# A change to a kernel

A Trainium2 kernel in Tile for eight cores. Each change is traced through the code before it is run; then its result is given, and at the end why.

## The inputs

From the reference program:

~~~python
kernel_name = 'mk_xattn_ffn_d1_seqx_r4_966a7a'
~~~

The reference program's inputs, by name, type and shape, before any split over the cores:

~~~text
x: bfloat16 [4, 512, 512]
ctx_512: bfloat16 [4, 512, 128]
L0_xattn_W: bfloat16 [1, 256]
L0_xattn_b: bfloat16 [1]
L0_ffn_gate_w: bfloat16 [16, 512]
L0_ffn_expert_gate_up: bfloat16 [16, 704, 512]
L0_ffn_expert_down: bfloat16 [16, 512, 352]
L0_ffn_shared_gate_up: bfloat16 [2816, 512]
L0_ffn_shared_down: bfloat16 [512, 1408]
L0_ffn_shared_gate_vec: bfloat16 [1, 512]
~~~

## The kernel

This version passes the check below.

~~~python
import numpy as np
import ml_dtypes
import concourse.bass as bass
from concourse import mybir
BF = mybir.dt.bfloat16
F32 = mybir.dt.float32
ALU = mybir.AluOpType
ACT = mybir.ActivationFunctionType
P = 128
H = 512
KT = 4
E = 16
I = 352
SI = 1408
C = 96
NT = 2
SHARD = ("core_a", "core_b", "hbm")
G8 = [list(range(8))]
def input_shard_spec():
    return {
        "x": (("core_a", "core_b"), "hbm", None),
        "ctx_512": (("core_a", "core_b"), None, None),
        "L0_ffn_expert_gate_up": (SHARD, None, None),
        "L0_ffn_expert_down": (SHARD, None, None),
    }
C1 = 64
C2 = 32
def _consts():
    p = np.arange(P)
    ident = np.eye(P)
    upper = (p[:, None] < p[None, :]).astype(np.float32)
    iota = np.broadcast_to(np.concatenate([np.arange(1, 65), -np.arange(33, 97)])[None, :], (P, P))
    sel = np.zeros((P, 4, P))
    for a in range(2):
        for m in range(P):
            r = m // 16
            sel[2 * r + a, a, m] = 1
            sel[16 + 2 * r + a, 2 + a, m] = 1
    cb = np.concatenate([upper, iota, sel.reshape(P, 4 * P)], axis=1)
    cf = np.zeros((P, 9), np.float32)
    for j in range(4):
        cf[:, j] = 16 * j + (p % 16) + 1
        cf[:, 4 + j] = -(16 * (j + 2) + (p % 16) + 1)
    cf[:, 8] = -0.5
    return ident.astype(ml_dtypes.bfloat16), cb.astype(ml_dtypes.bfloat16), cf
def kernel(tc, ins, outs):
    nc = tc.nc
    x, ctx = ins["x"], ins["ctx_512"]
    W, b = ins["L0_xattn_W"], ins["L0_xattn_b"]
    gate_w, egu, edn = ins["L0_ffn_gate_w"], ins["L0_ffn_expert_gate_up"], ins["L0_ffn_expert_down"]
    sgu, sdn, svec = ins["L0_ffn_shared_gate_up"], ins["L0_ffn_shared_down"], ins["L0_ffn_shared_gate_vec"]
    id_np, cb_np, cf_np = _consts()
    id_d = nc.inline_tensor(id_np, name="ident")
    cb_d = nc.inline_tensor(cb_np, name="cbf")
    cf_d = nc.inline_tensor(cf_np, name="cf32")
    with (
        tc.sbuf_pool(name="one", bufs=1) as one,
        tc.sbuf_pool(name="wk", bufs=3) as wk,
        tc.psum_pool(name="ps", bufs=1) as ps,
    ):
        def psum(tag, bufs, dtype=F32):
            return ps.tile([P, 512 if dtype == F32 else 1024], dtype, tag=tag, bufs=bufs, name=tag)
        def gu(dtype=F32):
            return psum("gu", 4, dtype)
        def dn(dtype=F32):
            return psum("dn", 2, dtype)
        x_t = [one.tile([P, H], BF, name=f"x{t}") for t in range(NT)]
        cx = one.tile([P, 4, P], BF, name="cx")
        cxo = one.tile([P, 2, P], BF, name="cxo")
        ident = one.tile([P, P], BF, name="ident")
        cb = one.tile([P, cb_np.shape[1]], BF, name="cb")
        cf = one.tile([P, 9], F32, name="cf")
        wij = one.tile([P, 2], BF, name="wij")
        bt = one.tile([P, 1], BF, name="bt")
        gw = one.tile([E + 1, H], BF, name="gw")
        zero = one.tile([P, 512], BF, name="zero")
        nc.vector.memset(zero[:], 0.0)
        nc.scalar.dma_start(out=cx[:], in_=ctx[0].rearrange("(n p) d -> p n d", p=P))
        nc.sync.dma_start(out=ident[:], in_=id_d[:, :])
        nc.scalar.dma_start(out=gw[:E], in_=gate_w[:, :])
        nc.sync.dma_start(out=x_t[0][:], in_=x[0, 0:P, :])
        nc.scalar.dma_start(out=gw[E:E + 1], in_=svec[:, :])
        nc.sync.dma_start(out=x_t[1][:], in_=x[0, P:2 * P, :])
        with nc.allow_non_contiguous_dma(reason="tiny column loads"):
            nc.gpsimd.dma_start(out=wij[:], in_=W[0].rearrange("(n p) -> p n", p=P))
            nc.gpsimd.dma_start(out=bt[:], in_=b[:].unsqueeze(0).to_broadcast([P, 1]))
        nc.gpsimd.dma_start(out=cf[:], in_=cf_d[:, :])
        pid = nc.sync.partition_id()
        half = pid % 2
        nc.sync.dma_start(
            out=cxo[:], in_=ctx[0, bass.ds(half * 256, 256), :].rearrange("(n p) d -> p n d", p=P)
        )
        nc.gpsimd.dma_start(out=cb[:], in_=cb_d[:, :])
        upper = cb[:, 0:128]
        iota = cb[:, 128:256]
        sel = cb[:, 256:768].rearrange("p (n m) -> p n m", n=4)
        ones = one.tile([P, P], BF, name="ones")
        nc.gpsimd.memset(ones[:], 1.0)
        id32 = one.tile([P, P], F32, name="id32")
        nc.gpsimd.tensor_copy(out=id32[:], in_=ident[:])
        def warm(n):
            for _ in range(n):
                d = gu()
                nc.tensor.matmul(d[:], lhsT=zero[:, :P], rhs=zero[:], start=True, stop=True)
        warm(7)
        sguT = one.tile([P, KT, 2 * SI], BF, name="sguT")
        sdnT = one.tile([P, SI // P, H], BF, name="sdnT")
        for lo, hi in ((0, 256), (256, 768), (768, 1408)):
            for o in (0, SI):
                nc.sync.dma_start_transpose(out=sguT[:, :, o + lo:o + hi], in_=sgu[o + lo:o + hi, :])
        eguT = [one.tile([P, KT, 2 * I], BF, name=f"eguT{a}") for a in range(2)]
        ednT = [one.tile([P, 3, H], BF, name=f"ednT{a}") for a in range(2)]
        nc.sync.dma_start_transpose(out=sdnT[:], in_=sdn[:, :])
        for a in range(2):
            nc.sync.dma_start_transpose(out=eguT[a][:], in_=egu[a])
        edn_r = [one.tile([P, 4, I], BF, name=f"ednr{a}") for a in range(2)]
        for a in range(2):
            nc.sync.dma_start(out=edn_r[a][:], in_=edn[a].rearrange("(n p) i -> p n i", p=P))
        def stats(src, eps, nm):
            st = wk.tile([P, 6], F32, name=nm + "st")
            nc.vector.bn_stats(out=st[:], in_=src)
            mv = one.tile([P, 2], F32, name=nm + "mv")
            nc.vector.bn_aggr(out=mv[:], in_=st[:])
            ve = wk.tile([P, 1], F32, name=nm + "ve")
            nc.vector.tensor_scalar(out=ve[:], in0=mv[:, 1:2], scalar1=eps, scalar2=None, op0=ALU.add)
            rstd = one.tile([P, 1], F32, name=nm + "rs")
            nc.gpsimd.tensor_tensor(out=rstd[:], in0=ve[:], in1=cf[:, 8:9], op=ALU.pow)
            return mv, rstd
        m1 = [stats(x_t[t][:], 1e-5, f"a{t}") for t in range(NT)]
        cxT = one.tile([P, 4, P], BF, name="cxT")
        cxoT = one.tile([P, 2, P], BF, name="cxoT")
        wjb = one.tile([P, P], BF, name="wjb")
        nc.gpsimd.tensor_copy(out=wjb[:], in_=wij[:, 1:2].to_broadcast([P, P]))
        hb = one.tile([P, 1], F32, name="hb")
        nc.gpsimd.tensor_scalar(out=hb[:], in0=bt[:], scalar1=0.5, scalar2=None, op0=ALU.mult)
        tp = gu(BF)
        for n in range(4):
            nc.tensor.transpose(tp[:, n * P:(n + 1) * P], cx[:, n, :], ident[:])
        nc.vector.tensor_copy(out=cxT[:], in_=tp[:, :512].rearrange("p (n m) -> p n m", n=4))
        sj = psum("sc", 2)
        nc.tensor.matmul(sj[:], lhsT=wjb[:], rhs=cxT[:].rearrange("p n m -> p (n m)"), start=True, stop=True)
        tp = gu(BF)
        for n in range(2):
            nc.tensor.transpose(tp[:, n * P:(n + 1) * P], cxo[:, n, :], ident[:])
        nc.scalar.copy(out=cxoT[:], in_=tp[:, :256].rearrange("p (n m) -> p n m", n=2))
        sip = dn()
        sib = one.tile([P, NT], F32, name="sib")
        for t in range(NT):
            nc.tensor.matmul(sip[:, t:t + 1], lhsT=cxoT[:, t, :], rhs=wij[:, 0:1], start=True, stop=True)
        nc.scalar.activation(out=sib[:], in_=sip[:, 0:NT], func=ACT.Identity, bias=hb[:], scale=0.5)
        z, th = [], []
        for t in range(NT):
            h_ = wk.tile([P, H], F32, name="th", bufs=2)
            nc.scalar.activation(out=h_[:], in_=sj[:], func=ACT.Tanh, bias=sib[:, t:t + 1], scale=0.5)
            th.append(h_)
        sas = []
        for t in range(NT):
            sa = wk.tile([P, 1], F32, name="sa")
            nc.vector.tensor_scalar(
                out=sa[:], in0=m1[t][1][:], scalar1=0.4 / 0.3, scalar2=1.0 / 0.3, op0=ALU.mult, op1=ALU.add
            )
            sas.append(sa)
        gwT = one.tile([P, KT, E + 1], BF, name="gwT")
        gwc = one.tile([P, KT, E + 1], F32, name="gwc")
        tp = gu(BF)
        for k in range(KT):
            nc.tensor.transpose(tp[:, k * 32:k * 32 + E + 1], gw[:, k * P:(k + 1) * P], ident[:E + 1, :E + 1])
        nc.vector.tensor_copy(out=gwT[:], in_=tp[:, :128].rearrange("p (k e) -> p k e", k=KT)[:, :, :E + 1])
        gs = dn()
        for k in range(KT):
            nc.tensor.matmul(gs[:, :E + 1], lhsT=ones[:], rhs=gwT[:, k, :], start=(k == 0), stop=(k == KT - 1))
        nc.vector.scalar_tensor_tensor(
            out=gwc[:], in0=gs[:, :E + 1].unsqueeze(1).to_broadcast([P, KT, E + 1]), scalar=-1.0 / H,
            in1=gwT[:], op0=ALU.mult, op1=ALU.add,
        )
        warm(3)
        for t in range(NT):
            zt = one.tile([P, H], F32, name=f"z{t}")
            nc.vector.scalar_tensor_tensor(
                out=zt[:], in0=x_t[t][:], scalar=sas[t][:], in1=th[t][:], op0=ALU.mult, op1=ALU.add
            )
            z.append(zt)
        mask = [one.tile([P, E], BF, name=f"mask{t}") for t in range(NT)]
        pw = [one.tile([P, 2 * E], BF, name=f"pw{t}") for t in range(NT)]
        gat = [one.tile([P, E, C1], BF, name=f"gat{t}") for t in range(NT)]
        ls_, mx_, m2 = [], [], []
        for t in range(NT):
            m2.append(stats(z[t][:], 1e-5 / 0.09, f"b{t}"))
        for t in range(NT):
            tp = gu()
            for k in range(KT):
                nc.tensor.transpose(tp[:, k * P:(k + 1) * P], z[t][:, k * P:(k + 1) * P], id32[:])
            zT = wk.tile([P, KT, P], F32, name="zT", bufs=2)
            nc.scalar.copy(out=zT[:], in_=tp[:].rearrange("p (k m) -> p k m", k=KT))
            lg = dn()
            for k in range(KT):
                nc.tensor.matmul(
                    lg[:, :E + 1], lhsT=zT[:, k, :], rhs=gwc[:, k, :], start=(k == 0), stop=(k == KT - 1)
                )
            ls = wk.tile([P, E + 1], F32, name="ls")
            nc.vector.tensor_copy(out=ls[:], in_=lg[:, :E + 1])
            mx = wk.tile([P, 8], F32, name="mx")
            nc.vector.max(out=mx[:], in_=ls[:, :E])
            nc.vector.tensor_scalar(out=mask[t][:], in0=ls[:, :E], scalar1=mx[:, 3:4], scalar2=None, op0=ALU.is_ge)
            pp = dn()
            nc.tensor.matmul(pp[:, :E], lhsT=upper, rhs=mask[t][:], start=True, stop=True)
            nc.vector.scalar_tensor_tensor(
                out=pw[t][:, 0:E], in0=pp[:, :E], scalar=float(-C if t else 1), in1=mask[t][:], op0=ALU.add, op1=ALU.mult
            )
            ls_.append(ls)
            mx_.append(mx)
            for q in range(2):
                nc.vector.tensor_tensor(
                    out=gat[t][:, 8 * q:8 * q + 8, :],
                    in0=iota[:, t * C1:(t + 1) * C1].unsqueeze(1).to_broadcast([P, 8, C1]),
                    in1=pw[t][:, 8 * q:8 * q + 8].unsqueeze(2).to_broadcast([P, 8, C1]), op=ALU.is_equal,
                )
        hh, hT = [], one.tile([P, KT, NT * P], BF, name="hT")
        for t in range(NT):
            mv, rstd = m2[t]
            nb = wk.tile([P, 1], F32, name="nb")
            nc.vector.tensor_scalar(out=nb[:], in0=mv[:, 0:1], scalar1=rstd[:], scalar2=-1.0, op0=ALU.mult, op1=ALU.mult)
            h_ = one.tile([P, H], BF, name=f"hh{t}")
            nc.scalar.activation(out=h_[:], in_=z[t][:], func=ACT.Identity, bias=nb[:], scale=rstd[:])
            hh.append(h_)
            tp = gu(BF)
            for k in range(KT):
                nc.tensor.transpose(tp[:, k * P:(k + 1) * P], h_[:, k * P:(k + 1) * P], ident[:])
            cp = nc.scalar.copy if t else nc.vector.tensor_copy
            cp(out=hT[:, :, t * P:(t + 1) * P], in_=tp[:, :512].rearrange("p (k m) -> p k m", k=KT))
        gsig = one.tile([P, NT], F32, name="gsig")
        x1 = []
        for t in range(NT):
            mv, rstd = m2[t]
            nm = wk.tile([P, 1], F32, name="nm")
            nc.vector.tensor_scalar(out=nm[:], in0=mx_[t][:, 0:1], scalar1=rstd[:], scalar2=-1.0, op0=ALU.mult, op1=ALU.mult)
            ex = wk.tile([P, E], F32, name="ex")
            nc.scalar.activation(out=ex[:], in_=ls_[t][:, :E], func=ACT.Exp, bias=nm[:], scale=rstd[:])
            sg = wk.tile([P, 1], F32, name="sg")
            hr = wk.tile([P, 1], F32, name="hr")
            nc.vector.tensor_scalar(out=hr[:], in0=rstd[:], scalar1=0.5, scalar2=None, op0=ALU.mult)
            nc.scalar.activation(out=sg[:], in_=ls_[t][:, E:E + 1], func=ACT.Tanh, scale=hr[:])
            nc.vector.tensor_scalar(out=gsig[:, t:t + 1], in0=sg[:], scalar1=0.5, scalar2=0.5, op0=ALU.mult, op1=ALU.add)
            em = wk.tile([P, E], F32, name="em")
            es = wk.tile([P, 1], F32, name="es")
            nc.vector.scalar_tensor_tensor(
                out=em[:], in0=ex[:], scalar=1.0, in1=mask[t][:], op0=ALU.mult, op1=ALU.mult, accum_out=es[:]
            )
            rs = wk.tile([P, 1], F32, name="rs")
            nc.vector.reciprocal(out=rs[:], in_=es[:])
            nc.vector.tensor_scalar(out=pw[t][:, E:2 * E], in0=em[:], scalar1=rs[:], scalar2=None, op0=ALU.mult)
            sb_ = wk.tile([P, 1], F32, name="sb")
            nc.vector.tensor_scalar(
                out=sb_[:], in0=m1[t][0][:, 0:1], scalar1=m1[t][1][:], scalar2=-0.4, op0=ALU.mult, op1=ALU.mult
            )
            nc.vector.tensor_scalar(out=sb_[:], in0=sb_[:], scalar1=0.3, scalar2=None, op0=ALU.add)
            x1t = one.tile([P, H], F32, name=f"x1{t}")
            nc.gpsimd.tensor_scalar(out=x1t[:], in0=z[t][:], scalar1=0.3, scalar2=sb_[:], op0=ALU.mult, op1=ALU.add)
            x1.append(x1t)
        send1 = one.tile([P, 8, KT, 2 * C1], BF, name="send1")
        send2 = one.tile([P, 8, KT, 2 * C2], BF, name="send2")
        recv1 = one.tile([P, 8, KT, 2, C1], BF, name="recv1")
        recv2 = one.tile([P, 8, KT, 2, C2], BF, name="recv2")
        for q in range(2):
            for k in range(KT):
                pt = psum("sc", 2)
                nc.tensor.matmul(
                    pt[:], lhsT=hh[0][:, k * P:(k + 1) * P],
                    rhs=gat[0][:, 8 * q:8 * q + 8, :].rearrange("p e c -> p (e c)"), start=True, stop=False,
                )
                nc.tensor.matmul(
                    pt[:].rearrange("p (e c) -> p e c", e=8)[:, :, C2:C1], lhsT=hh[1][:, k * P:(k + 1) * P],
                    rhs=gat[1][:, 8 * q:8 * q + 8, 0:C2], start=False, stop=True,
                )
                cp = nc.vector.tensor_copy if k % 2 else nc.scalar.copy
                cp(out=send1[:, 4 * q:4 * q + 4, k, :], in_=pt[:].rearrange("p (s f) -> p s f", s=4))
        for k in range(KT):
            pt = psum("sc", 2)
            nc.tensor.matmul(
                pt[:], lhsT=hh[1][:, k * P:(k + 1) * P], rhs=gat[1][:, :, C2:C1], start=True, stop=True,
            )
            cp = nc.vector.tensor_copy if k % 2 else nc.scalar.copy
            cp(out=send2[:, :, k, :], in_=pt[:].rearrange("p (s f) -> p s f", s=8))
        pwT = one.tile([2 * E, NT * P], BF, name="pwT")
        tp = dn(BF)
        for t in range(NT):
            nc.tensor.transpose(tp[:2 * E, t * P:(t + 1) * P], pw[t][:], ident[:])
        nc.scalar.copy(out=pwT[:], in_=tp[:2 * E, :NT * P])
        sct = []
        for a in range(2):
            pb = dn()
            nc.tensor.matmul(pb[:, :256], lhsT=sel[:2 * E, a, :], rhs=pwT[:], start=True, stop=True)
            nc.tensor.matmul(pb[:, 256:512], lhsT=sel[:2 * E, 2 + a, :], rhs=pwT[:], start=True, stop=True)
            pbs = one.tile([P, 512], BF, name=f"pbs{a}")
            nc.scalar.copy(out=pbs[:], in_=pb[:])
            s = one.tile([P, NT, 4, P], BF, name=f"sct{a}")
            for t in range(NT):
                for j in range(4):
                    nc.vector.scalar_tensor_tensor(
                        out=s[:, t, j], in0=pbs[:, t * P:(t + 1) * P], scalar=cf[:, 4 * t + j:4 * t + j + 1],
                        in1=pbs[:, 256 + t * P:256 + (t + 1) * P], op0=ALU.is_equal, op1=ALU.mult,
                    )
            sct.append(s)
        shm = one.tile([P, SI // P, 256], BF, name="shm")
        for i in range(SI // P):
            pg, pu = gu(), gu()
            for ptile, off in ((pg, 0), (pu, SI)):
                for k in range(KT):
                    nc.tensor.matmul(
                        ptile[:, :256], lhsT=sguT[:, k, off + i * P:off + (i + 1) * P], rhs=hT[:, k, :],
                        start=(k == 0), stop=(k == KT - 1),
                    )
            sg = wk.tile([P, 256], BF, name="sgs")
            nc.scalar.activation(out=sg[:], in_=pg[:, :256], func=ACT.Silu)
            nc.vector.tensor_tensor(out=shm[:, i, :], in0=pu[:, :256], in1=sg[:], op=ALU.mult)
        def shared_down(t):
            pd = dn()
            for i in range(SI // P):
                nc.tensor.matmul(
                    pd[:], lhsT=shm[:, i, t * P:(t + 1) * P], rhs=sdnT[:, i, :],
                    start=(i == 0), stop=(i == SI // P - 1),
                )
            nc.vector.scalar_tensor_tensor(
                out=x1[t][:], in0=pd[:], scalar=gsig[:, t:t + 1], in1=x1[t][:], op0=ALU.mult, op1=ALU.add
            )
        shared_down(0)
        for a in range(2):
            for i in range(3):
                w = 96 if i == 2 else P
                tp = dn(BF)
                for m in range(4):
                    nc.tensor.transpose(tp[:w, m * P:(m + 1) * P], edn_r[a][:, m, i * P:i * P + w], ident[:])
                cp = nc.vector.tensor_copy if i % 2 else nc.scalar.copy
                cp(out=ednT[a][:w, i, :], in_=tp[:w, :512])
        yR = [[one.tile([P, nj * H], BF, name=f"yR{p}{a}") for a in range(2)] for p, nj in enumerate((4, 2))]
        allo = [one.tile([P, 8, H], BF, name="allo0"), one.tile([P, 2, 8, 256], BF, name="allo1")]
        fin = [one.tile([P, H], BF, name=f"fin{t}") for t in range(NT)]
        o = outs[0][:, :, :].flatten_outer_dims().rearrange("(r t p) f -> t p r f", r=8, t=NT)
        with tc.collective(
            replica_groups=G8,
            shared_outs=[recv1[:], recv2[:], *(yR[p][a][:] for p in range(2) for a in range(2)), allo[0][:], allo[1][:]],
            sems=9,
        ) as cc:
            sem = list(cc.sems)
            for s_, (src, dst) in enumerate(((send1, recv1), (send2, recv2))):
                inc = cc.remote_dma_broadcast_einops(
                    dst[:].rearrange("p r k a c -> p r (k a c)"), src[:].rearrange("p s k f -> p s (k f)"),
                    remote_sem=sem[s_], rearrange="R p S f -> S p R f",
                )
                cc.wait_inc(sem[s_], inc, acquire=[dst[:]])
            for p, (rv, cw, nj) in enumerate(((recv1, C1, 4), (recv2, C2, 2))):
                ncol = 8 * cw
                for a in range(2):
                    hm = one.tile([P, 3, 4, 8, 16], BF, name=f"hm{p}{a}", tag=f"hm{a}")
                    y = one.tile([P, nj * H], BF, name=f"y{p}{a}", tag=f"y{a}", padded_shape=[P, 4 * H])
                    for i in range(3):
                        w = 96 if i == 2 else P
                        pg, pu = gu(), gu()
                        for u, ptile in enumerate((pg, pu)):
                            for k in range(KT):
                                c0 = u * I + i * P
                                nc.tensor.matmul(
                                    ptile[:w, :ncol], lhsT=eguT[a][:, k, c0:c0 + w], rhs=rv[:, :, k, a, :],
                                    start=(k == 0), stop=(k == KT - 1),
                                )
                        sg = wk.tile([P, ncol], BF, name=f"sge{p}")
                        nc.scalar.activation(out=sg[:w], in_=pg[:w, :ncol], func=ACT.Silu)
                        nc.vector.tensor_tensor(
                            out=hm[:w, i, :nj].rearrange("p j s c -> p s j c"),
                            in0=pu[:w, :ncol].rearrange("p (s j c) -> p s j c", s=8, j=nj),
                            in1=sg[:w].rearrange("p (s j c) -> p s j c", s=8, j=nj), op=ALU.mult,
                        )
                    for j in range(nj):
                        pd = dn()
                        for i in range(3):
                            w = 96 if i == 2 else P
                            nc.tensor.matmul(
                                pd[:], lhsT=hm[:w, i, j].rearrange("p s c -> p (s c)"), rhs=ednT[a][:w, i, :],
                                start=(i == 0), stop=(i == 2),
                            )
                        cp = nc.vector.tensor_copy if j % 2 else nc.scalar.copy
                        cp(out=y[:, j * H:(j + 1) * H], in_=pd[:])
                    s_ = 2 + 2 * p + a
                    inc = cc.remote_dma_broadcast_einops(
                        yR[p][a][:], y[:], remote_sem=sem[s_], rearrange="R (S c) f -> S (R c) f",
                    )
                    cc.wait_inc(sem[s_], inc, acquire=[yR[p][a][:]])
                if p == 0:
                    pc = psum("sc", 2)
                    for a in range(2):
                        for j in range(4):
                            nc.tensor.matmul(
                                pc[:], lhsT=sct[a][:, 0, j], rhs=yR[0][a][:, j * H:(j + 1) * H],
                                start=(a == 0 and j == 0), stop=(a == 1 and j == 3),
                            )
                    nc.vector.tensor_tensor(out=fin[0][:], in0=pc[:], in1=x1[0][:], op=ALU.add)
                    inc = cc.remote_dma_broadcast_einops(
                        allo[0][:], fin[0][:], remote_sem=sem[6], repeat="R p f -> S p R f",
                    )
                    cc.wait_inc(sem[6], inc, acquire=[allo[0][:]])
                    nc.sync.dma_start(out=o[0], in_=allo[0][:])
                    pch = [psum("sc", 2) for _ in range(2)]
                if p == 1:
                    shared_down(1)
                for h in range(2):
                    c = slice(h * 256, (h + 1) * 256)
                    for a in range(2):
                        for j in range(2):
                            src = yR[p][a]
                            j0 = j + 2 * (1 - p)
                            nc.tensor.matmul(
                                pch[h][:, :256], lhsT=sct[a][:, 1, 2 * p + j],
                                rhs=src[:, j0 * H + h * 256:j0 * H + (h + 1) * 256],
                                start=(p == 0 and a == 0 and j == 0), stop=(p == 1 and a == 1 and j == 1),
                            )
                    if p == 0:
                        continue
                    nc.vector.tensor_tensor(out=fin[1][:, c], in0=pch[h][:, :256], in1=x1[1][:, c], op=ALU.add)
                    inc = cc.remote_dma_broadcast_einops(
                        allo[1][:, h], fin[1][:, c], remote_sem=sem[7 + h], repeat="R p f -> S p R f",
                    )
                    cc.wait_inc(sem[7 + h], inc, acquire=[allo[1][:, h]])
                    nc.sync.dma_start(out=o[1, :, 0:4, c], in_=allo[1][:, h, 0:4])
                    nc.scalar.dma_start(out=o[1, :, 4:8, c], in_=allo[1][:, h, 4:8])
~~~

## The check

Each version is built for the chip and then run in the instruction-level simulator with its race detector on. The run must end, and the outputs must be finite and agree with the reference within bounds. A version can fail by a data race, a semaphore race, a deadlock, NaN or inf, wrong values, a read of memory that it has not written, or a refusal by the build. The simulator fills memory that was never written with NaN and refuses most reads of bytes that still belong to an earlier tile. Tile gives a tile its slot at its first write; tiles of one tag take their slots in the order in which the code first writes them, while other ready work may be reordered; a deadlock over slots is found when the kernel is built. The race detector takes semaphore waits and drains, with what follows from them, as order. Queue order serves between TensorE's matmuls and transposes, except in the row-tile case below; on another engine it does not order a compute instruction's write after an earlier compute instruction's read, whatever the distance. It also counts as data races, when nothing orders them, two engines on one PSUM bank and 32-partition quadrant, reads included; two matmuls from different row tiles of one tiling mode into one bank and quadrant; and two Pool instructions in which different Q7 cores both read or both write the same 16 partitions, the cores being counted from each operand's start partition. A wait on an engine's compute instruction covers its earlier compute instructions. Most reads of SBUF or PSUM bytes last written under another tensor's name are refused, padding included.

## Change 1, to the kernel above

~~~diff
--- before.py
+++ after.py
@@ -36,22 +36,24 @@
             r = m // 16
             sel[2 * r + a, a, m] = 1
             sel[16 + 2 * r + a, 2 + a, m] = 1
-    cb = np.concatenate([upper, iota, sel.reshape(P, 4 * P)], axis=1)
+    cb = np.concatenate([upper, iota], axis=1)
     cf = np.zeros((P, 9), np.float32)
     for j in range(4):
         cf[:, j] = 16 * j + (p % 16) + 1
         cf[:, 4 + j] = -(16 * (j + 2) + (p % 16) + 1)
     cf[:, 8] = -0.5
-    return ident.astype(ml_dtypes.bfloat16), cb.astype(ml_dtypes.bfloat16), cf
+    bf = ml_dtypes.bfloat16
+    return ident.astype(bf), cb.astype(bf), sel.reshape(P, 4 * P).astype(bf), cf
 def kernel(tc, ins, outs):
     nc = tc.nc
     x, ctx = ins["x"], ins["ctx_512"]
     W, b = ins["L0_xattn_W"], ins["L0_xattn_b"]
     gate_w, egu, edn = ins["L0_ffn_gate_w"], ins["L0_ffn_expert_gate_up"], ins["L0_ffn_expert_down"]
     sgu, sdn, svec = ins["L0_ffn_shared_gate_up"], ins["L0_ffn_shared_down"], ins["L0_ffn_shared_gate_vec"]
-    id_np, cb_np, cf_np = _consts()
+    id_np, cb_np, sel_np, cf_np = _consts()
     id_d = nc.inline_tensor(id_np, name="ident")
     cb_d = nc.inline_tensor(cb_np, name="cbf")
+    sel_d = nc.inline_tensor(sel_np, name="sel")
     cf_d = nc.inline_tensor(cf_np, name="cf32")
     with (
         tc.sbuf_pool(name="one", bufs=1) as one,
@@ -66,15 +68,12 @@
             return psum("dn", 2, dtype)
         x_t = [one.tile([P, H], BF, name=f"x{t}") for t in range(NT)]
         cx = one.tile([P, 4, P], BF, name="cx")
-        cxo = one.tile([P, 2, P], BF, name="cxo")
         ident = one.tile([P, P], BF, name="ident")
         cb = one.tile([P, cb_np.shape[1]], BF, name="cb")
         cf = one.tile([P, 9], F32, name="cf")
         wij = one.tile([P, 2], BF, name="wij")
         bt = one.tile([P, 1], BF, name="bt")
         gw = one.tile([E + 1, H], BF, name="gw")
-        zero = one.tile([P, 512], BF, name="zero")
-        nc.vector.memset(zero[:], 0.0)
         nc.scalar.dma_start(out=cx[:], in_=ctx[0].rearrange("(n p) d -> p n d", p=P))
         nc.sync.dma_start(out=ident[:], in_=id_d[:, :])
         nc.scalar.dma_start(out=gw[:E], in_=gate_w[:, :])
@@ -85,24 +84,14 @@
             nc.gpsimd.dma_start(out=wij[:], in_=W[0].rearrange("(n p) -> p n", p=P))
             nc.gpsimd.dma_start(out=bt[:], in_=b[:].unsqueeze(0).to_broadcast([P, 1]))
         nc.gpsimd.dma_start(out=cf[:], in_=cf_d[:, :])
-        pid = nc.sync.partition_id()
-        half = pid % 2
-        nc.sync.dma_start(
-            out=cxo[:], in_=ctx[0, bass.ds(half * 256, 256), :].rearrange("(n p) d -> p n d", p=P)
-        )
         nc.gpsimd.dma_start(out=cb[:], in_=cb_d[:, :])
         upper = cb[:, 0:128]
         iota = cb[:, 128:256]
-        sel = cb[:, 256:768].rearrange("p (n m) -> p n m", n=4)
+        sel = one.tile([P, 4, P], BF, name="sel")
+        pid = nc.tensor.partition_id()
+        own = (pid % 2) * 2
         ones = one.tile([P, P], BF, name="ones")
         nc.gpsimd.memset(ones[:], 1.0)
-        id32 = one.tile([P, P], F32, name="id32")
-        nc.gpsimd.tensor_copy(out=id32[:], in_=ident[:])
-        def warm(n):
-            for _ in range(n):
-                d = gu()
-                nc.tensor.matmul(d[:], lhsT=zero[:, :P], rhs=zero[:], start=True, stop=True)
-        warm(7)
         sguT = one.tile([P, KT, 2 * SI], BF, name="sguT")
         sdnT = one.tile([P, SI // P, H], BF, name="sdnT")
         for lo, hi in ((0, 256), (256, 768), (768, 1408)):
@@ -116,147 +105,208 @@
         edn_r = [one.tile([P, 4, I], BF, name=f"ednr{a}") for a in range(2)]
         for a in range(2):
             nc.sync.dma_start(out=edn_r[a][:], in_=edn[a].rearrange("(n p) i -> p n i", p=P))
-        def stats(src, eps, nm):
-            st = wk.tile([P, 6], F32, name=nm + "st")
-            nc.vector.bn_stats(out=st[:], in_=src)
-            mv = one.tile([P, 2], F32, name=nm + "mv")
-            nc.vector.bn_aggr(out=mv[:], in_=st[:])
-            ve = wk.tile([P, 1], F32, name=nm + "ve")
-            nc.vector.tensor_scalar(out=ve[:], in0=mv[:, 1:2], scalar1=eps, scalar2=None, op0=ALU.add)
-            rstd = one.tile([P, 1], F32, name=nm + "rs")
-            nc.gpsimd.tensor_tensor(out=rstd[:], in0=ve[:], in1=cf[:, 8:9], op=ALU.pow)
-            return mv, rstd
-        m1 = [stats(x_t[t][:], 1e-5, f"a{t}") for t in range(NT)]
-        cxT = one.tile([P, 4, P], BF, name="cxT")
-        cxoT = one.tile([P, 2, P], BF, name="cxoT")
-        wjb = one.tile([P, P], BF, name="wjb")
-        nc.gpsimd.tensor_copy(out=wjb[:], in_=wij[:, 1:2].to_broadcast([P, P]))
-        hb = one.tile([P, 1], F32, name="hb")
-        nc.gpsimd.tensor_scalar(out=hb[:], in0=bt[:], scalar1=0.5, scalar2=None, op0=ALU.mult)
-        tp = gu(BF)
-        for n in range(4):
-            nc.tensor.transpose(tp[:, n * P:(n + 1) * P], cx[:, n, :], ident[:])
-        nc.vector.tensor_copy(out=cxT[:], in_=tp[:, :512].rearrange("p (n m) -> p n m", n=4))
-        sj = psum("sc", 2)
-        nc.tensor.matmul(sj[:], lhsT=wjb[:], rhs=cxT[:].rearrange("p n m -> p (n m)"), start=True, stop=True)
-        tp = gu(BF)
-        for n in range(2):
-            nc.tensor.transpose(tp[:, n * P:(n + 1) * P], cxo[:, n, :], ident[:])
-        nc.scalar.copy(out=cxoT[:], in_=tp[:, :256].rearrange("p (n m) -> p n m", n=2))
-        sip = dn()
-        sib = one.tile([P, NT], F32, name="sib")
-        for t in range(NT):
-            nc.tensor.matmul(sip[:, t:t + 1], lhsT=cxoT[:, t, :], rhs=wij[:, 0:1], start=True, stop=True)
-        nc.scalar.activation(out=sib[:], in_=sip[:, 0:NT], func=ACT.Identity, bias=hb[:], scale=0.5)
-        z, th = [], []
-        for t in range(NT):
-            h_ = wk.tile([P, H], F32, name="th", bufs=2)
-            nc.scalar.activation(out=h_[:], in_=sj[:], func=ACT.Tanh, bias=sib[:, t:t + 1], scale=0.5)
-            th.append(h_)
-        sas = []
-        for t in range(NT):
-            sa = wk.tile([P, 1], F32, name="sa")
-            nc.vector.tensor_scalar(
-                out=sa[:], in0=m1[t][1][:], scalar1=0.4 / 0.3, scalar2=1.0 / 0.3, op0=ALU.mult, op1=ALU.add
+        nc.sync.dma_start(out=sel[:], in_=sel_d[:, :].rearrange("p (n m) -> p n m", n=4))
+        EN = mybir.EngineType
+        V, G, A, T = nc.vector, nc.gpsimd, nc.scalar, nc.tensor
+        def tile1(shape, dtype, name):
+            return one.tile(shape, dtype, name=name)
+        cxT = tile1([P, 4, P], BF, "cxT")
+        wjb, wib, hb = tile1([P, P], BF, "wjb"), tile1([P, P], BF, "wib"), tile1([P, 1], F32, "hb")
+        sjb, sib = tile1([P, 4], F32, "sjb"), tile1([P, NT], F32, "sib")
+        thT = tile1([P, KT, 256], F32, "thT")
+        th = [wk.tile([P, H], F32, name="th", bufs=2) for _ in range(NT)]
+        xT = [wk.tile([P, KT, P], BF, name="xT", bufs=2) for _ in range(NT)]
+        gwT, gwc = tile1([P, KT, E + 1], BF, "gwT"), tile1([P, KT, E + 1], F32, "gwc")
+        gwh = tile1([P, 2, KT, E + 1], BF, "gwh")
+        def pair(shape, dtype, name):
+            return [one.tile(shape, dtype, name=f"{name}{t}") for t in range(NT)]
+        s6 = pair([P, 6], F32, "s6")
+        mv1, mv2 = pair([P, 2], F32, "mv1"), pair([P, 2], F32, "mv2")
+        ve, rs1, rs2, sas = pair([P, 1], F32, "ve"), pair([P, 1], F32, "rs1"), pair([P, 1], F32, "rs2"), pair([P, 1], F32, "sas")
+        lx, ls, mx = pair([P, E + 1], F32, "lx"), pair([P, E + 1], F32, "ls"), pair([P, 8], F32, "mx")
+        z, hh, x1 = pair([P, H], F32, "z"), pair([P, H], BF, "hh"), pair([P, H], F32, "x1")
+        mask, pw = pair([P, E], BF, "mask"), pair([P, 2 * E], BF, "pw")
+        gat = pair([P, E, C1], BF, "gat")
+        nb, nm, hr, ex, em = pair([P, 1], F32, "nb"), pair([P, 1], F32, "nm"), pair([P, 1], F32, "hr"), pair([P, E], F32, "ex"), pair([P, E], F32, "em")
+        es, rs, sg, sb = pair([P, 1], F32, "es"), pair([P, 1], F32, "rs"), pair([P, 1], F32, "sg"), pair([P, 1], F32, "sb")
+        gsig = tile1([P, NT], F32, "gsig")
+        hT = tile1([P, KT, NT * P], BF, "hT")
+        def bn(src, t):
+            V.bn_stats(out=s6[t][:], in_=src)
+        def aggr(mv, t):
+            V.bn_aggr(out=mv[t][:], in_=s6[t][:])
+        def veps(mv, t, eps):
+            V.tensor_scalar(out=ve[t][:], in0=mv[t][:, 1:2], scalar1=eps, scalar2=None, op0=ALU.add)
+        def rstd(dst, t):
+            G.tensor_tensor(out=dst[t][:], in0=ve[t][:], in1=cf[:, 8:9], op=ALU.pow)
+        def small(eng, out, in0, s1, s2=None, op0=ALU.mult, op1=None):
+            if op1 is None:
+                eng.tensor_scalar(out=out, in0=in0, scalar1=s1, scalar2=None, op0=op0)
+            else:
+                eng.tensor_scalar(out=out, in0=in0, scalar1=s1, scalar2=s2, op0=op0, op1=op1)
+        def onehot(eng, t, q):
+            eng.tensor_tensor(
+                out=gat[t][:, 8 * q:8 * q + 8, :],
+                in0=iota[:, t * C1:(t + 1) * C1].unsqueeze(1).to_broadcast([P, 8, C1]),
+                in1=pw[t][:, 8 * q:8 * q + 8].unsqueeze(2).to_broadcast([P, 8, C1]), op=ALU.is_equal,
             )
-            sas.append(sa)
-        gwT = one.tile([P, KT, E + 1], BF, name="gwT")
-        gwc = one.tile([P, KT, E + 1], F32, name="gwc")
-        tp = gu(BF)
-        for k in range(KT):
-            nc.tensor.transpose(tp[:, k * 32:k * 32 + E + 1], gw[:, k * P:(k + 1) * P], ident[:E + 1, :E + 1])
-        nc.vector.tensor_copy(out=gwT[:], in_=tp[:, :128].rearrange("p (k e) -> p k e", k=KT)[:, :, :E + 1])
-        gs = dn()
-        for k in range(KT):
-            nc.tensor.matmul(gs[:, :E + 1], lhsT=ones[:], rhs=gwT[:, k, :], start=(k == 0), stop=(k == KT - 1))
-        nc.vector.scalar_tensor_tensor(
-            out=gwc[:], in0=gs[:, :E + 1].unsqueeze(1).to_broadcast([P, KT, E + 1]), scalar=-1.0 / H,
-            in1=gwT[:], op0=ALU.mult, op1=ALU.add,
-        )
-        warm(3)
-        for t in range(NT):
-            zt = one.tile([P, H], F32, name=f"z{t}")
-            nc.vector.scalar_tensor_tensor(
-                out=zt[:], in0=x_t[t][:], scalar=sas[t][:], in1=th[t][:], op0=ALU.mult, op1=ALU.add
+        def four(tp, dst, eng):
+            cp = eng.copy if eng is A else eng.tensor_copy
+            cp(out=dst, in_=tp[:, :512].rearrange("p (k m) -> p k m", k=4))
+        with tc.manual_schedule(engines={EN.PE, EN.Activation, EN.DVE, EN.Pool}):
+            G.tensor_copy(out=wib[:], in_=wij[:, 0:1].to_broadcast([P, P]))
+            small(G, hb[:], bt[:], 0.5)
+            G.tensor_copy(out=wjb[:], in_=wij[:, 1:2].to_broadcast([P, P]))
+            tp = gu(BF)
+            for n in range(4):
+                T.transpose(tp[:, n * P:(n + 1) * P], cx[:, n, :], ident[:])
+            four(tp, cxT[:], V)
+            tpg = gu(BF)
+            for k in range(KT):
+                T.transpose(tpg[:, k * 32:k * 32 + E + 1], gw[:, k * P:(k + 1) * P], ident[:E + 1, :E + 1])
+            V.tensor_copy(out=gwT[:], in_=tpg[:, :128].rearrange("p (k e) -> p k e", k=KT)[:, :, :E + 1])
+            bn(x_t[0][:], 0)
+            tpx = [gu(BF), gu(BF)]
+            for k in range(KT):
+                T.transpose(tpx[0][:, k * P:(k + 1) * P], x_t[0][:, k * P:(k + 1) * P], ident[:])
+            cols = dn()
+            for n in range(4):
+                T.matmul(cols[:, n:n + 1], lhsT=cxT[:, n, :], rhs=wij[:, 1:2], start=True, stop=True)
+            A.activation(out=sjb[:], in_=cols[:, :4], func=ACT.Identity, bias=hb[:], scale=0.5)
+            si = psum("sc", 2)
+            T.matmul(
+                si[:, :256].rearrange("p (n m) -> p n m", n=2), lhsT=wib[:], rhs=cxT[:, bass.ds(own, 2), :],
+                start=True, stop=True,
             )
-            z.append(zt)
-        mask = [one.tile([P, E], BF, name=f"mask{t}") for t in range(NT)]
-        pw = [one.tile([P, 2 * E], BF, name=f"pw{t}") for t in range(NT)]
-        gat = [one.tile([P, E, C1], BF, name=f"gat{t}") for t in range(NT)]
-        ls_, mx_, m2 = [], [], []
-        for t in range(NT):
-            m2.append(stats(z[t][:], 1e-5 / 0.09, f"b{t}"))
-        for t in range(NT):
-            tp = gu()
-            for k in range(KT):
-                nc.tensor.transpose(tp[:, k * P:(k + 1) * P], z[t][:, k * P:(k + 1) * P], id32[:])
-            zT = wk.tile([P, KT, P], F32, name="zT", bufs=2)
-            nc.scalar.copy(out=zT[:], in_=tp[:].rearrange("p (k m) -> p k m", k=KT))
-            lg = dn()
-            for k in range(KT):
-                nc.tensor.matmul(
-                    lg[:, :E + 1], lhsT=zT[:, k, :], rhs=gwc[:, k, :], start=(k == 0), stop=(k == KT - 1)
-                )
-            ls = wk.tile([P, E + 1], F32, name="ls")
-            nc.vector.tensor_copy(out=ls[:], in_=lg[:, :E + 1])
-            mx = wk.tile([P, 8], F32, name="mx")
-            nc.vector.max(out=mx[:], in_=ls[:, :E])
-            nc.vector.tensor_scalar(out=mask[t][:], in0=ls[:, :E], scalar1=mx[:, 3:4], scalar2=None, op0=ALU.is_ge)
-            pp = dn()
-            nc.tensor.matmul(pp[:, :E], lhsT=upper, rhs=mask[t][:], start=True, stop=True)
-            nc.vector.scalar_tensor_tensor(
-                out=pw[t][:, 0:E], in0=pp[:, :E], scalar=float(-C if t else 1), in1=mask[t][:], op0=ALU.add, op1=ALU.mult
+            colt = dn()
+            for t in range(NT):
+                T.matmul(colt[:, t:t + 1], lhsT=cxT[:, bass.ds(own + t, 1), :], rhs=wij[:, 0:1], start=True, stop=True)
+            sj = psum("sc", 2)
+            T.matmul(sj[:], lhsT=wjb[:], rhs=cxT[:].rearrange("p n m -> p (n m)"), start=True, stop=True)
+            gs = gu()
+            for k in range(KT):
+                T.matmul(gs[:, :E + 1], lhsT=ones[:], rhs=gwT[:, k, :], start=(k == 0), stop=(k == KT - 1))
+            for k in range(KT):
+                T.transpose(tpx[1][:, k * P:(k + 1) * P], x_t[1][:, k * P:(k + 1) * P], ident[:])
+            for k in range(KT):
+                A.activation(out=thT[:, k, :], in_=si[:, :256], func=ACT.Tanh, bias=sjb[:, k:k + 1], scale=0.5)
+                if k == 0:
+                    A.activation(out=sib[:], in_=colt[:, :NT], func=ACT.Identity, bias=hb[:], scale=0.5)
+            for t in range(NT):
+                A.activation(out=th[t][:], in_=sj[:], func=ACT.Tanh, bias=sib[:, t:t + 1], scale=0.5)
+            aggr(mv1, 0)
+            V.scalar_tensor_tensor(
+                out=gwc[:], in0=gs[:, :E + 1].unsqueeze(1).to_broadcast([P, KT, E + 1]), scalar=-1.0 / H,
+                in1=gwT[:], op0=ALU.mult, op1=ALU.add,
             )
-            ls_.append(ls)
-            mx_.append(mx)
-            for q in range(2):
-                nc.vector.tensor_tensor(
-                    out=gat[t][:, 8 * q:8 * q + 8, :],
-                    in0=iota[:, t * C1:(t + 1) * C1].unsqueeze(1).to_broadcast([P, 8, C1]),
-                    in1=pw[t][:, 8 * q:8 * q + 8].unsqueeze(2).to_broadcast([P, 8, C1]), op=ALU.is_equal,
-                )
-        hh, hT = [], one.tile([P, KT, NT * P], BF, name="hT")
-        for t in range(NT):
-            mv, rstd = m2[t]
-            nb = wk.tile([P, 1], F32, name="nb")
-            nc.vector.tensor_scalar(out=nb[:], in0=mv[:, 0:1], scalar1=rstd[:], scalar2=-1.0, op0=ALU.mult, op1=ALU.mult)
-            h_ = one.tile([P, H], BF, name=f"hh{t}")
-            nc.scalar.activation(out=h_[:], in_=z[t][:], func=ACT.Identity, bias=nb[:], scale=rstd[:])
-            hh.append(h_)
-            tp = gu(BF)
-            for k in range(KT):
-                nc.tensor.transpose(tp[:, k * P:(k + 1) * P], h_[:, k * P:(k + 1) * P], ident[:])
-            cp = nc.scalar.copy if t else nc.vector.tensor_copy
-            cp(out=hT[:, :, t * P:(t + 1) * P], in_=tp[:, :512].rearrange("p (k m) -> p k m", k=KT))
-        gsig = one.tile([P, NT], F32, name="gsig")
-        x1 = []
-        for t in range(NT):
-            mv, rstd = m2[t]
-            nm = wk.tile([P, 1], F32, name="nm")
-            nc.vector.tensor_scalar(out=nm[:], in0=mx_[t][:, 0:1], scalar1=rstd[:], scalar2=-1.0, op0=ALU.mult, op1=ALU.mult)
-            ex = wk.tile([P, E], F32, name="ex")
-            nc.scalar.activation(out=ex[:], in_=ls_[t][:, :E], func=ACT.Exp, bias=nm[:], scale=rstd[:])
-            sg = wk.tile([P, 1], F32, name="sg")
-            hr = wk.tile([P, 1], F32, name="hr")
-            nc.vector.tensor_scalar(out=hr[:], in0=rstd[:], scalar1=0.5, scalar2=None, op0=ALU.mult)
-            nc.scalar.activation(out=sg[:], in_=ls_[t][:, E:E + 1], func=ACT.Tanh, scale=hr[:])
-            nc.vector.tensor_scalar(out=gsig[:, t:t + 1], in0=sg[:], scalar1=0.5, scalar2=0.5, op0=ALU.mult, op1=ALU.add)
-            em = wk.tile([P, E], F32, name="em")
-            es = wk.tile([P, 1], F32, name="es")
-            nc.vector.scalar_tensor_tensor(
-                out=em[:], in0=ex[:], scalar=1.0, in1=mask[t][:], op0=ALU.mult, op1=ALU.mult, accum_out=es[:]
-            )
-            rs = wk.tile([P, 1], F32, name="rs")
-            nc.vector.reciprocal(out=rs[:], in_=es[:])
-            nc.vector.tensor_scalar(out=pw[t][:, E:2 * E], in0=em[:], scalar1=rs[:], scalar2=None, op0=ALU.mult)
-            sb_ = wk.tile([P, 1], F32, name="sb")
-            nc.vector.tensor_scalar(
-                out=sb_[:], in0=m1[t][0][:, 0:1], scalar1=m1[t][1][:], scalar2=-0.4, op0=ALU.mult, op1=ALU.mult
-            )
-            nc.vector.tensor_scalar(out=sb_[:], in0=sb_[:], scalar1=0.3, scalar2=None, op0=ALU.add)
-            x1t = one.tile([P, H], F32, name=f"x1{t}")
-            nc.gpsimd.tensor_scalar(out=x1t[:], in0=z[t][:], scalar1=0.3, scalar2=sb_[:], op0=ALU.mult, op1=ALU.add)
-            x1.append(x1t)
+            veps(mv1, 0, 1e-5)
+            rstd(rs1, 0)
+            V.tensor_copy(out=gwh[:, 0], in_=gwc[:])
+            bn(x_t[1][:], 1)
+            V.tensor_tensor(out=gwh[:, 1], in0=gwc[:], in1=gwh[:, 0], op=ALU.subtract)
+            aggr(mv1, 1)
+            four(tpx[0], xT[0][:], V)
+            veps(mv1, 1, 1e-5)
+            rstd(rs1, 1)
+            small(V, sas[0][:], rs1[0][:], 0.4 / 0.3, 1.0 / 0.3, ALU.mult, ALU.add)
+            four(tpx[1], xT[1][:], V)
+            small(V, sas[1][:], rs1[1][:], 0.4 / 0.3, 1.0 / 0.3, ALU.mult, ALU.add)
+            lgx = dn()
+            for n in range(2):
+                for k in range(KT):
+                    T.matmul(
+                        lgx[:, :E + 1], lhsT=xT[0][:, k, :], rhs=gwh[:, n, k, :],
+                        start=(n == 0 and k == 0), stop=(n == 1 and k == KT - 1),
+                    )
+            small(V, lx[0][:], lgx[:, :E + 1], sas[0][:])
+            lgt = [gu(), gu()]
+            lgx = dn()
+            for t in range(NT):
+                if t:
+                    for n in range(2):
+                        for k in range(KT):
+                            T.matmul(
+                                lgx[:, :E + 1], lhsT=xT[1][:, k, :], rhs=gwh[:, n, k, :],
+                                start=(n == 0 and k == 0), stop=(n == 1 and k == KT - 1),
+                            )
+                for k in range(KT):
+                    T.matmul(
+                        lgt[t][:, :E + 1], lhsT=thT[:, k, t * P:(t + 1) * P], rhs=gwc[:, k, :],
+                        start=(k == 0), stop=(k == KT - 1),
+                    )
+            def zz(eng, t):
+                eng.scalar_tensor_tensor(
+                    out=z[t][:], in0=x_t[t][:], scalar=sas[t][:], in1=th[t][:], op0=ALU.mult, op1=ALU.add
+                )
+            def logits(t):
+                V.tensor_tensor(out=ls[t][:], in0=lgt[t][:, :E + 1], in1=lx[t][:], op=ALU.add)
+            def top(t):
+                V.max(out=mx[t][:], in_=ls[t][:, :E])
+            def choose(t):
+                V.tensor_scalar(out=mask[t][:], in0=ls[t][:, :E], scalar1=mx[t][:, 3:4], scalar2=None, op0=ALU.is_ge)
+            def prefix(t):
+                pp = dn()
+                T.matmul(pp[:, :E], lhsT=upper, rhs=mask[t][:], start=True, stop=True)
+                return pp
+            def slots(t, pp):
+                V.scalar_tensor_tensor(
+                    out=pw[t][:, 0:E], in0=pp[:, :E], scalar=float(-C if t else 1), in1=mask[t][:], op0=ALU.add, op1=ALU.mult
+                )
+            def norm2(t):
+                small(V, nb[t][:], mv2[t][:, 0:1], rs2[t][:], -1.0, ALU.mult, ALU.mult)
+                A.activation(out=hh[t][:], in_=z[t][:], func=ACT.Identity, bias=nb[t][:], scale=rs2[t][:])
+                tp = gu(BF)
+                for k in range(KT):
+                    T.transpose(tp[:, k * P:(k + 1) * P], hh[t][:, k * P:(k + 1) * P], ident[:])
+                return tp
+            def expo(t):
+                small(V, nm[t][:], mx[t][:, 0:1], rs2[t][:], -1.0, ALU.mult, ALU.mult)
+                small(V, hr[t][:], rs2[t][:], 0.5)
+                A.activation(out=ex[t][:], in_=ls[t][:, :E], func=ACT.Exp, bias=nm[t][:], scale=rs2[t][:])
+                A.activation(out=sg[t][:], in_=ls[t][:, E:E + 1], func=ACT.Tanh, scale=hr[t][:])
+            zz(V, 0)
+            zz(G, 1)
+            small(V, lx[1][:], lgx[:, :E + 1], sas[1][:])
+            logits(0)
+            bn(z[0][:], 0)
+            top(0)
+            aggr(mv2, 0)
+            choose(0)
+            veps(mv2, 0, 1e-5 / 0.09)
+            rstd(rs2, 0)
+            pp0 = prefix(0)
+            bn(z[1][:], 1)
+            slots(0, pp0)
+            aggr(mv2, 1)
+            logits(1)
+            veps(mv2, 1, 1e-5 / 0.09)
+            rstd(rs2, 1)
+            tph = [norm2(0), None]
+            top(1)
+            choose(1)
+            pp1 = prefix(1)
+            onehot(V, 0, 0)
+            onehot(V, 0, 1)
+            tph[1] = norm2(1)
+            slots(1, pp1)
+            four(tph[0], hT[:, :, 0:P], V)
+            onehot(V, 1, 0)
+            onehot(V, 1, 1)
+            four(tph[1], hT[:, :, P:2 * P], A)
+            for t in range(NT):
+                expo(t)
+            for t in range(NT):
+                small(V, gsig[:, t:t + 1], sg[t][:], 0.5, 0.5, ALU.mult, ALU.add)
+                V.scalar_tensor_tensor(
+                    out=em[t][:], in0=ex[t][:], scalar=1.0, in1=mask[t][:], op0=ALU.mult, op1=ALU.mult, accum_out=es[t][:]
+                )
+            for t in range(NT):
+                V.reciprocal(out=rs[t][:], in_=es[t][:])
+                small(G, sb[t][:], mv1[t][:, 0:1], rs1[t][:], -0.4, ALU.mult, ALU.mult)
+            for t in range(NT):
+                small(V, pw[t][:, E:2 * E], em[t][:], rs[t][:])
+                small(G, sb[t][:], sb[t][:], 0.3, None, ALU.add)
+                G.tensor_scalar(out=x1[t][:], in0=z[t][:], scalar1=0.3, scalar2=sb[t][:], op0=ALU.mult, op1=ALU.add)
         send1 = one.tile([P, 8, KT, 2 * C1], BF, name="send1")
         send2 = one.tile([P, 8, KT, 2 * C2], BF, name="send2")
         recv1 = one.tile([P, 8, KT, 2, C1], BF, name="recv1")
~~~

### Trace

1. The diff, hunk by hunk.
   - `_consts`: `sel` leaves `cb`, which shrinks from 768 to 256 columns, and becomes its own inline tensor.
   - Tiles `cxo`, `zero` and `id32`, the `warm` matmuls and the sync-side `partition_id` go. `own = (pid % 2) * 2` on `nc.tensor` arrives.
   - `sel` is loaded on the sync queue after `edn_r`.
   - `stats` and the whole front part are replaced by preallocated tiles, helpers and a `tc.manual_schedule` over PE, Activation, DVE and Pool. PSUM tags `gu` (4), `dn` (2) and `sc` (2) are used in a new order.
   - New math: `thT` holds the transposed tanh, `xT` the transposed x, and `gwh` a hi/lo bf16 split of `gwc`. Logits are `lx + lgt`. `zz(G, 1)` moves one z tile to Pool.

2. Is any removed name still read? After the block the code reads `hh[0]`, `hh[1]`, `gat`, `pw`, `sel`, `x1`, `gsig`, `hT`, `cf`, `ident`. All are defined. `warm`, `zero`, `id32`, `cxo`, `m1` and `m2` have no remaining reader. `sg` is rebound later in the shared loop, but `expo` is called before that. Generated names: pair `rs` gives rs0, rs1; pair `rs1` gives rs10, rs11; pair `x1` gives x10, x11 beside x_t's x0, x1. No two tiles in `one` share a name.

3. `sel` and `cb`. `upper = cb[:, 0:128]` and `iota = cb[:, 128:256]` cover exactly 256 columns. `sel` is [128, 4, 128], filled from a 512-column tensor viewed as n=4, the same layout as before. Its DMA is the only writer, and it comes before `sel[:2 * E, a, :]` is read.

4. Is the own-half indexing right? The old load took ctx rows from `half*256`. `cxT[:, n, :]` holds rows n*128 to n*128+127. For an odd core own = 2, so `bass.ds(own, 2)` covers blocks 2 and 3, and `ds(own + t, 1)` blocks 2 and 3. The largest end is 3 + 1 = 4, inside the dimension. For an even core it is blocks 0 and 1. Partitions stay in dim 0. The last access gives lhsT the shape [128, 1, 128]: the free size is 128 and the output `colt[:, t:t+1]` has 128 partitions, so the counts agree.

5. Values of `thT`. `cols[m, n]` is ctx row n*128+m times wj, and `sjb` is half of it plus `hb`. For k, `thT[p, k, tok] = tanh(0.5*si[tok] + sjb[p, k])`, where h = k*128+p. The row form is `tanh(0.5*sj[h] + sib[tok])`, with `hb` inside `sib`. Each counts the bias once, so they agree. `cols` is four groups with start=True in one bank; the Trainium skill's PSUM page says first_mm clears bits, not data, and nothing accumulates afterwards, so earlier columns survive.

6. Logits. z = sas*x + th, so z·gwc = sas*(x·gwc) + th·gwc. `lx` is sas times `lgx`, a per-token scalar on 128 token partitions. `lgx` sums n=0 (hi) and n=1 (lo): start at (0,0), stop at (1,3), eight matmuls. x is exactly bf16, so only the residue of a two-term split is lost, about 2^-17 relative. `lgt` is fp32 by fp32. Is top-4 selection at risk? No more than at rounding level.

7. `gu` slots, in order of first write: `tp`, `tpg`, `tpx[0]`, `gs`, `tpx[1]`, `lgt[0]`, `lgt[1]`, `tph[0]`, `tph[1]`. Although `tpx[1]` is created early, it is first written after `gs`.
   - `tpx[1]` needs `tp` freed: V's `four` to cxT, first in V's order.
   - `lgt[0]` needs `tpg` freed by the gwT copy.
   - `lgt[1]` needs `gs` freed by the gwc op, which precedes V's wait for `lgx`.
   - `tph[0]` needs `tpx[0]` freed by `four(tpx[0])`; `tph[1]` needs `tpx[1]`, copied before `sas[1]`.
   All of the releasing reads sit before anything on V that waits for the new tile.

8. `dn` slots: `cols`, `colt`, `lgx`(0), `lgx`(1), `pp0`, `pp1`. `lgx`(0) needs `cols` read by A's `sjb`; `lgx`(1) needs `colt` read by `sib`, after `thT` k=0. That activation needs `si`, issued on PE before `colt`. `pp0` needs `lx[0]`, and `pp1` needs `lx[1]`; V issues both before `choose(0)` and `choose(1)`. `sc`: `si` and `sj` take two banks; the first later `pt` needs `si` finished by A. No cycle.

9. Fixed orders across engines. PE: lgx0, lgt0, lgx1, lgt1, pp0, tph0, pp1, tph1. V: lx0, zz0, lx1, logits0, bn, top0, choose0, then bn(z1), slots0, logits1, nb0, top1, choose1, onehots, nb1, slots1. V's `bn(z[1])` needs Pool's `zz(G, 1)`, which Pool issues before `rstd(rs2, 0)` and which needs `sas[1]` and `th[1]`, both earlier. PE's tph0 needs hh0, from nb0, which V issues before choose1. slots1 needs pp1, and PE puts it ahead of tph1. A runs hh0, hh1, `four`, then the exps; hh1 needs nb1, which waits on nothing from those. The orders agree.

10. Reused buffers. `s6` and `ve` are written again for z. The second `veps` on V overwrites what Pool's first pow read; `sas` already depends on that pow, and the dependency tracker covers the overwrite as well. `sb` is updated in place on Pool over the same partitions by the same cores, with a tracked dependency.

11. Operand legality. Pool ops read only SBUF: `wij`, `bt`, `ve`, `cf`, `x_t`, `sas`, `th`, `mv1`, `rs1`, `sb`, `z`. V's `logits` has one PSUM input, and `lx` one PSUM input and a pointer scalar. Transposes write BF tiles from bf16 inputs. Matmul pairs are bf16 with bf16, fp32 with fp32. `scalar_tensor_tensor` on Pool is a new engine for that op, and the Trainium skill does not say it is refused. A register-held offset on matmul's stationary operand is element-aligned at multiples of 128.

12. Later data. `sjb` is read at columns 0 to 3, all written; `gwT` at 17 of 17 per k; `xT` and `thT` fully written. SBUF growth, chiefly `thT` at 4 KiB, is about offset by the removed tiles.

13. Weighing: the arithmetic is equivalent, the slot orders have no cycle, and every read has a writer. The riskiest new access is `cxT[:, bass.ds(own + t, 1), :]` as stationary operand; `own + t` ≤ 3 keeps it inside cxT's four blocks. A builder refusal of that operand or of Pool's fused op is the remaining doubt. The forecast is a pass.

Verdict before the run: it passes the check (chance of passing: 75 in 100).

### Result

The version was refused by the build.

~~~text
ValueError: I-310: Engine Pool is invalid for TensorScalarPtr instruction. Must be DVE. A scalar_tensor_tensor runs only on the Vector engine (DVE), and the compiler refuses the program. Use nc.vector.scalar_tensor_tensor
~~~

## Trying a fix

The message refuses a `scalar_tensor_tensor`, named there as TensorScalarPtr, on Pool: that op runs only on DVE. The helper `zz(eng, t)` calls `eng.scalar_tensor_tensor`, and the change's line `zz(G, 1)` binds `eng` to `nc.gpsimd`. The kernel before made both z tiles on `nc.vector`. Steps 11 and 13 left this operand choice as a doubt but forecast a pass. The repair can form `z[1]` from `x_t[1]`, `sas[1]` and `th[1]` on an engine that takes the fused op. `zz(V, 1)` does so with the same rounding and no further tile; splitting it into two Pool ops would add an intermediate write. Every other `scalar_tensor_tensor` printed is on V or `nc.vector`. The remaining Pool computations are copies, `memset`, `tensor_scalar` and `tensor_tensor`, forms the kernel already used there.

~~~diff
--- before.py
+++ after.py
@@ -266,5 +266,5 @@
                 A.activation(out=sg[t][:], in_=ls[t][:, E:E + 1], func=ACT.Tanh, scale=hr[t][:])
             zz(V, 0)
-            zz(G, 1)
+            zz(V, 1)
             small(V, lx[1][:], lgx[:, :E + 1], sas[1][:])
             logits(0)
~~~

Both z tiles now use the permitted engine. V's `zz` for t=1 waits for `th[1]`, which Activation makes from `sj` and `sib` without needing any later V instruction; `sas[1]` is already earlier on V. PE can finish both `lgx` groups meanwhile, so no cycle arises, and no tile or count is added. The register-held `cxT` operands or another build rule may still hide a second fault, but a pass is likelier. Chance of passing: 77 in 100.

The patched version passed the check.

The run confirms that the build accepts `zz(V, 1)` and that the check finds no second fault behind the refusal; the patched version was not run on a chip. The patch cures the fault: `z[1]` keeps its value and no order is added beyond the queue that V already has. It gives up the Pool share of the z computation, a small part of the change. The printed code shows no other place to mend.

## Why change 1 failed

The deciding rule comes from the build's message: the fused `scalar_tensor_tensor` is accepted on the Vector engine alone. Before the change these lines were protected because `nc.vector` was written out in the z loop. The helper made the engine a parameter, and the call for the second tile then chose one that the instruction does not have.

On a chip. The build refuses this version, so no program exists and nothing reaches a chip.

The trace in hindsight. Step 11 is where the trace went wrong. It noted that "`scalar_tensor_tensor` on Pool is a new engine for that op" and still let the pairing stand, with no rule that allowed it. Step 13 kept it only as "remaining doubt" and ranked the register-offset operand `cxT[:, bass.ds(own + t, 1), :]` as riskiest; the patched version keeps that operand and passed.

The printed code gave a hint: every `scalar_tensor_tensor` in the kernel before the change is on `nc.vector`, while `nc.gpsimd` gets, besides DMAs, only `tensor_scalar`, `tensor_tensor`, copies and memset. That pattern does not prove the rule, but it marks `zz(G, 1)` as the one Pool operation without a precedent.

Step 9's order holds for the version that it traces: the onehots it lists before nb1 are those of tile 0, and the onehots of tile 1 follow `slots(1, pp1)`, where its list ends. In the patched version `bn(z[1][:], 1)` no longer waits for Pool to write `z[1]`.

To carry over. When a change passes an engine as a helper's argument, check each engine and operation pair the calls produce: `scalar_tensor_tensor` is accepted only on the Vector engine, while the `tensor_scalar` and `tensor_tensor` calls that this kernel gives to Pool are accepted there.
